# A change to a kernel

A Trainium2 kernel in raw Bass. Each change is traced through the code before it is run; then its result is given, and at the end why.

## The inputs

The reference program's inputs, by name, type and shape:

~~~text
x: float32 [64, 32, 512]
itok_B_0_15: int32 [64]
itok_Bx16_0_63: int32 [64, 16]
itok_B_207_1644: int32 [64]
itok_B_0_7: int32 [64]
L0_cond_weights: float32 [16, 32, 32]
L0_ffn_qweight: int32 [64, 512]
L0_ffn_qzeros: int32 [4, 64]
L0_ffn_scales: float16 [4, 512]
L0_ffn_bias: float16 [512]
L1_cond_Wq: float32 [4096, 512]
L1_cond_Wk: float32 [1024, 512]
L1_cond_Wv: float32 [1024, 512]
L1_cond_Wo: float32 [512, 4096]
L1_cond_q_norm_w: float32 [128]
L1_cond_k_norm_w: float32 [128]
L1_cond_k_cache: float32 [64, 32, 8, 128]
L1_cond_v_cache: float32 [64, 32, 8, 128]
L1_ffn_W_up: float32 [512, 512]
L1_ffn_gate_w: float32 [4, 512]
L1_ffn_expert_bias: float32 [4]
L1_ffn_lora_A: float32 [4, 8, 512]
L1_ffn_lora_B: float32 [4, 512, 8]
L2_cond_W: float32 [512, 512]
L2_cond_lora_A: float32 [16, 512, 16]
L2_cond_lora_B: float32 [16, 16, 512]
L2_ffn_w1q: float32 [1376, 128]
L2_ffn_a1: float32 [2, 512]
L2_ffn_b1: float32 [1376, 2]
L2_ffn_w3q: float32 [1376, 128]
L2_ffn_a3: float32 [2, 512]
L2_ffn_b3: float32 [1376, 2]
L2_ffn_w2q: float32 [512, 344]
L2_ffn_a2: float32 [2, 1376]
L2_ffn_b2: float32 [512, 2]
L3_cond_W: float32 [512, 512]
L3_cond_Wr: float32 [8, 512]
L3_cond_A: float32 [8, 16, 512]
L3_cond_B: float32 [8, 512, 16]
L3_ffn_qweight_t: int8 [512, 512]
L3_ffn_wscale: float32 [512]
L3_ffn_bias: float32 [512]
~~~

## The kernel

This version passes the check below. Parts that the changes do not touch are left out, as marked.

~~~python
from contextlib import ExitStack
import numpy as np
import concourse.bass as bass
from concourse import mybir
F32 = mybir.dt.float32
BF16 = mybir.dt.bfloat16
F16 = mybir.dt.float16
I32 = mybir.dt.int32
U32 = mybir.dt.uint32
ALU = mybir.AluOpType
ACT = mybir.ActivationFunctionType
AX = mybir.AxisListType
P = 128
B, S, HID = 64, 32, 512
KC = HID // P
GB = P // S
GROUPS = B // GB
D = 128
HQ, HK = 32, 8
REP = HQ // HK
HALVES = 2
HKH, HQH = HK // HALVES, HQ // HALVES
HT = HQH + HKH
PAGES, PSIZE, NPP = 64, 32, 16
L = NPP * PSIZE
LC = L // P
KEYS = L + S
PAGES1 = NPP + 1 - P // PSIZE
KEYS1 = PAGES1 * PSIZE
ROUNDS = HALVES * GROUPS
UNITS = GB * HKH
SCALE = 1.0 / float(np.sqrt(D))
EPS = 1e-6
NEG = -1e30
NT = (HQH + 2 * HKH) * D // 512
NQT = HT * D // 512
STEPS, STEPS1, RSTEPS = 17, 8, 8
TURNS = D // S
def blocks_turned(r, b):
    return NQT + TURNS * GB * (r - 1) + TURNS * (b + 1)
# ... lines 41 to 67 left out
ROPE_PARTS = [[(0, 12, 0)], [(12, HQH - 12, 0), (HQH, HKH, 2)]]
def make_tables(e, W, cosine, sine):
    for i, t in enumerate((cosine, sine)):
        part = lambda v: v[:, :, :].rearrange("p (s b) (h n) -> p s b h n", b=2, h=2)[:, :, i, :, :]
        e.tensor_tensor(part(W.tab), t.unsqueeze(1).unsqueeze(1).broadcast_to([P, 2, 2, D // 2]), part(W.w4), ALU.mult).then_inc(W.tab_made, 1)
def rotate(e, W, r, i, gathers=None):
    H2 = D // 2
# ... lines 75 to 78 left out
    for t0, t1 in ((0, 1), (1, 2), (2, 3)) if i == 0 else ((3, NQT),):
        a, b = 4 * t0, 4 * t1
        e.wait_ge(W.summed, NQT * r + t1)
        e.sem_inc(W.passed, 1)
        e.tensor_scalar(ss[:, a:b], ss[:, a:b], 1.0 / D, EPS, ALU.mult, ALU.add).then_inc(rstd_step, 1)
        e.wait_ge(rstd_step, powers + 1)
        e.tensor_tensor(rstd[:, a:b], ss[:, a:b], mhalf[:, a:b], ALU.pow).then_inc(rstd_step, 1)
        powers = powers + 2
        e.wait_ge(rstd_step, powers)
        e.wait_ge(W.raw_copied, NT * r + t1)
        e.tensor_tensor(raw[:, a:b, :], raw[:, a:b, :], rstd[:, a:b].unsqueeze(2).broadcast_to([P, b - a, D]), ALU.mult).then_inc(rope_step, 1)
        done = done + 1
    e.wait_ge(rope_step, done)
# ... lines 92 to 95 left out
    for a, m, t in ROPE_PARTS[i]:
        e.tensor_tensor(rot[:, a:a + m, :], raw[:, a:a + m, :], tab[:, t, :].unsqueeze(1).broadcast_to([P, m, D]), ALU.mult).then_inc(rope_step, 1)
    done = done + len(ROPE_PARTS[i])
    for half, (to, of) in enumerate(((0, H2), (H2, 0))):
# ... lines 100 to 103 left out
        for a, m, t in ROPE_PARTS[i]:
            e.tensor_tensor(tmp[:, a - h0:a - h0 + m, :], raw[:, a:a + m, of:of + H2],
                            tab[:, t + 1, to:to + H2].unsqueeze(1).broadcast_to([P, m, H2]), ALU.mult).then_inc(rope_step, 1)
        done = done + len(ROPE_PARTS[i])
        e.wait_ge(rope_step, done)
# ... lines 109 to 111 left out
def attention(nc, sb, pb, sem, wqkv, wo, o_last, dma_wqkv, dma_wo, x1T_d, tab_d, y_d, A, ident, iota, seqf, v_rows, load_beside, W):
# ... lines 113 to 119 left out
    nmax = sb("nmax", [P, 2], F32)
    rsum = sb("rsum", [P, 2], F32)
    rinv = sb("rinv", [P, 2], F32)
    p_sb = sb("p_sb", [P, 2, L], F32)
    p_last = sb("p_last", [P, 2, HKH, S], F32)
    pT = sb("pT", [P, 2, LC, P], F32)
    pT_new = sb("pT_new", [P, 2, P], F32)
    oT = sb("oT", [P, 2, HQH, P], F32)
    y_sb = sb("y_sb", [P, HID], F32)
    FROM, TURNED = 512 - KEYS1, 768
    ps_s = [pb(f"ps_s{i}", [P, 1024], F32) for i in range(2)]
    ps_pT = pb("ps_pT", [P, LC * P], F32)
    ps_oT = pb("ps_oT", [P, HKH, P], F32)
    ps_t = [pb(f"ps_t{i}", [P, 512], F32) for i in range(2)]
    scores = lambda u: ps_s[u % 2][:, FROM:FROM + KEYS]
    turned_new = lambda u: ps_s[u % 2][:, TURNED:TURNED + P]
    dma_x, dma_tab, dma_y = sem("dma_x"), sem("dma_tab"), sem("dma_y")
    dma_vn = [sem(f"dma_vn{b}") for b in range(GB)]
    v_cleared = sem("v_cleared")
    scored, masked, mask_made, exped = sem("scored"), sem("masked"), sem("mask_made"), sem("exped")
    p_turned, p_copied_a, p_copied_v = sem("p_turned"), sem("p_copied_a"), sem("p_copied_v")
    weighed, inverted, normed, o_copied = (sem(n) for n in ("weighed", "inverted", "normed", "o_copied"))
    wo_done, y_copied = sem("wo_done"), sem("y_copied")
    TURN_AT = {11: (1, 1), 12: (1, 1), 13: (1, 0), 14: (1, 1), 15: (1, 0), 0: (1, 2), 1: (1, 2), 2: (1, 1)}
    TURN_NEXT = sum(sum(TURN_AT[u]) for u in range(11, 16))
    OUT_AT = {6: (0, 2), 7: (2, 4), 8: (4, 5), 9: (5, 7), 10: (7, 8), 11: (8, 10), 12: (10, 11), 13: (11, 13), 14: (13, 14), 15: (14, 16)}
    LAST_OUT_AT = {u: (2 * u - 4, 2 * u - 2) if u < 6 else (u + 2, u + 3) for u in range(2, 14)}
    LAST_Y_AT = max(LAST_OUT_AT) + 1
    PLACE_AT = {0: (0, 1), 4: (0, 2), 8: (0, 3), 13: (1, 0)}
    bank_of = lambda t: (t + 1) % 2
    def wait(e, s, n):
        if not isinstance(n, int) or n > 0:
            e.wait_ge(s, n)
    def rounds(e, body):
        body(0)
        with e.Fori(1, ROUNDS - 1) as r:
            body(r)
        body(ROUNDS - 1)
    def pairs(e, body):
        body(0, 0)
        body(1, 1)
        with e.Fori(1, GROUPS // 2 - 1) as k:
            for i in range(2):
                body(2 * k + i, i)
        for r in range(GROUPS - 2, GROUPS + 2):
            body(r, r % 2)
        with e.Fori(GROUPS // 2 + 1, GROUPS - 1) as k:
            for i in range(2):
                body(2 * k + i, i)
        body(ROUNDS - 2, 0)
        body(ROUNDS - 1, 1)
    is_ = lambda r, n: isinstance(r, int) and r == n
    last = lambda r: is_(r, ROUNDS - 1)
    first = lambda r: is_(r, 0)
    def ahead(r, u, n):
        if u + n < UNITS:
            return r, u + n
        return None if last(r) else (r + 1, u + n - UNITS)
    with nc.Block() as block:
        @block.sync
        def _(e):
            def load_new(r, a):
                wait(e, weighed, UNITS * (r - 1) + HKH * (a + 1))
                e.wait_ge(raw_copied, NT * (r + 1))
                for h in range(HKH):
                    at = slice(h * D, h * D + D)
                    e.dma_start(v_new[S * h:S * h + S, a, at], v_raw[S * a:S * a + S, at]).then_inc(dma_vn[a], 16)
            def body(r, half, g):
                for b in range(GB):
# ... lines 189 to 195 left out
                    if b == 3 and not last(r):
                        load_new(r + 1, 0)
                    wait(e, scored, UNITS * r + HKH * (b - 1))
                    for j, page in enumerate(pages):
                        e.dma_start(k_sb[:, b % 2, j, :, :], A["kT"][bass.ds(page * HALVES + half, 1), :, :, :].rearrange("a d h s -> (a d) h s")).then_inc(dma_k[b % 2], 16)
# ... lines 201 to 221 left out
        def _(e):
            def load_w(half):
                for t in range(NT):
                    at = slice(512 * t, 512 * t + 512)
                    e.dma_start(wqkv[:, :, at], A["wqkv_w"][half][:, :, at]).then_inc(dma_wqkv, 16)
            def load_x(g, stored, r):
                for s, n in zip(W.out_xT, stored):
                    e.wait_ge(s, 16 * n)
                e.wait_ge(W.tab_made, 2 * r)
                e.dma_start(xT[:, :, :], x1T_d[bass.ds(g, 1), :, :, :].rearrange("a p k n -> (a p) k n")).then_inc(dma_x, 16)
                e.dma_start(csn[:, :, :], tab_d[bass.ds(g, 1), :, :, :].rearrange("a p k n -> (a p) k n")).then_inc(dma_tab, 16)
            def load_rows(r):
                for i in range(2):
                    e.wait_ge(dma_v[i], 16 * LC * 2 * r)
                e.tensor_copy(v_row[:, :, :], v_rows[:, bass.ds(r * (GB * LC), GB * LC)].rearrange("p (b c) -> p b c", b=GB)).then_inc(rows_ready, 1)
                e.wait_ge(rows_ready, r + 1)
            def load_v(r, b):
                wait(e, weighed, UNITS * r + HKH * (b - 1))
                e.sem_inc(passed, 1)
                for c in range(LC):
                    e.indirect_dma_start(out=v_sb[:, b % 2, c, :], out_offset=None, in_=A["v_rows_w"],
                                         in_offset=bass.IndirectOffsetOnAxis(ap=v_row[:, b, c:c + 1], axis=0)).then_inc(dma_v[b % 2], 16)
# ... lines 244 to 278 left out
        def _(e):
            def project(r, t, k0, k1):
                if k0 == 0:
# ... lines 282 to 284 left out
                    if t == 1:
                        wait(e, y_copied, r - 2)
                    if is_(r, GROUPS) and t == 0:
                        e.wait_ge(dma_wqkv, 16 * NT)
# ... lines 289 to 294 left out
            def out_product(r, i, h0, h1):
                if h0 == 0:
                    if is_(r, 0) or is_(r, GROUPS):
                        e.wait_ge(dma_wo, 32 if is_(r, GROUPS) else 16)
                    e.wait_ge(o_copied, GB * (r + 1))
                    wait(e, y_copied, r)
                    e.wait_ge(raw_copied, NT * ROUNDS if is_(r, ROUNDS - 1) or is_(r, ROUNDS - 2) else NT * (r + 3))
                for h in range(h0, h1):
                    m = e.matmul(ps_t[0][:, :], oT[:, i, h, :], wo[:, h, :], start=h == 0, stop=h == HQH - 1)
                if h1 == HQH:
                    m.then_inc(wo_done, 1)
            def score(r, u, i):
                b, h = divmod(u, HKH)
                n = UNITS * r + u
                if h == 0:
                    if first(r):
                        e.wait_ge(q_copied, NQT)
                    else:
                        e.wait_ge(q_turned, blocks_turned(r, b))
                    e.wait_ge(dma_k[b % 2], 16 * NPP * (2 * r + b // 2 + 1))
                    e.wait_ge(placed, GB * r + b + 1)
                wait(e, normed, 2 * (n - 1))
                wait(e, p_copied_v, GB * r + (u - 1) // HKH)
                q = qkT[:, b, REP * h:REP * h + REP, :].rearrange("p r s -> p (r s)")
                e.matmul(ps_s[u % 2][:, FROM:512], q, k_sb[:, b % 2, 0:PAGES1, h, :], start=True, stop=True)
                e.matmul(ps_s[u % 2][:, 512:FROM + KEYS], q, k_sb[:, b % 2, PAGES1:NPP + 1, h, :], start=True, stop=True).then_inc(scored, 1)
            def turn_p(r, u):
                b, h = divmod(u, HKH)
                n = UNITS * r + u
                e.wait_ge(normed, 2 * n + 1)
                wait(e, p_copied_a, n)
                for c in range(LC):
                    m = e.transpose(ps_pT[:, c * P:(c + 1) * P], p_sb[:, u % 2, c * P:(c + 1) * P], ident[:, :])
                if h == HKH - 1:
                    e.wait_ge(normed, 2 * n + 2)
                    m = e.transpose(turned_new(u), p_last[:, b % 2, :, :].rearrange("p h s -> p (h s)"), ident[:, :])
                m.then_inc(p_turned, 1)
            def weigh(r, u):
                b, h = divmod(u, HKH)
                n = UNITS * r + u
                if h == 0:
                    e.wait_ge(dma_v[b % 2], 16 * LC * (2 * r + b // 2 + 1))
                    wait(e, o_copied, GB * r + b)
                e.wait_ge(p_copied_a, n + 1)
                for c in range(LC):
                    m = e.matmul(ps_oT[:, h, :], v_sb[:, b % 2, c, h * D:(h + 1) * D], pT[:, u % 2, c, :], start=h == 0 and c == 0, stop=False)
                if h == HKH - 1:
                    e.wait_ge(dma_vn[b], 16 * HKH * (r + 1))
                    e.wait_ge(p_copied_v, GB * r + b + 1)
                    for a in range(HKH):
                        m = e.matmul(ps_oT[:, a, :], v_new[:, b, a * D:(a + 1) * D], pT_new[:, b % 2, :], start=False, stop=a == HKH - 1)
                m.then_inc(weighed, 1)
            def body(r, i):
                for u in range(UNITS):
                    h0, h1 = (LAST_OUT_AT if last(r) else OUT_AT).get(u, (0, 0))
                    if ahead(r, u, 2) is not None:
                        score(*ahead(r, u, 2), i if u + 2 < UNITS else 1 - i)
                    if u < NT and not last(r):
# ... lines 353 to 364 left out
            turn_p(0, 0)
            pairs(e, body)
        @block.scalar
        def _(e):
            def raw_copy(r, t):
                e.wait_ge(projected, NT * r + t + 1)
                if t == 0:
                    wait(e, rope_step, STEPS * r)
                if t < NQT:
                    e.activation(raw[:, 4 * t:4 * t + 4, :], ps_t[bank_of(t)][:, :].rearrange("p (h d) -> p h d", h=4), ACT.Copy).then_inc(raw_copied, 1)
                    e.wait_ge(raw_copied, NT * r + t + 1)
                    e.activation(ps_t[bank_of(t)][:, :], ps_t[bank_of(t)][:, :], ACT.Square).then_inc(squared, 1)
                else:
                    for a in range(GB):
                        wait(e, dma_vn[a], 16 * HKH * r)
                    e.activation(v_raw[:, :], ps_t[bank_of(t)][:, :], ACT.Copy).then_inc(raw_copied, 1)
            def exp(r, u):
                n = UNITS * r + u
                e.wait_ge(masked, n + 1)
                e.activation(scores(u), scores(u), ACT.Exp, bias=nmax[:, u % 2:u % 2 + 1], scale=-1.0,
                             accum_out=rsum[:, u % 2:u % 2 + 1]).then_inc(exped, 1)
            def copy_pT(r, u):
                n = UNITS * r + u
                e.wait_ge(p_turned, n + 1)
                wait(e, weighed, n - 1)
                e.activation(pT[:, u % 2, :, :], ps_pT[:, :].rearrange("p (c n) -> p c n", c=LC), ACT.Copy).then_inc(p_copied_a, 1)
            def copy_oT(r, b, i):
                e.wait_ge(weighed, UNITS * r + HKH * (b + 1))
                if b == 0:
                    wait(e, wo_done, r - 1)
                to = o_last if last(r) else oT[:, i, :, :]
                e.activation(to[:, :, S * b:S * b + S], ps_oT[:, :, :].rearrange("p a (h s) -> p (a h) s", h=REP), ACT.Copy).then_inc(o_copied, 1)
            def copy_y(r):
                e.wait_ge(wo_done, r + 1)
                wait(e, dma_y, 16 * r)
                e.activation(y_sb[:, :], ps_t[0][:, :], ACT.Copy).then_inc(y_copied, 1)
            def place(r, b):
                if first(r):
                    e.wait_ge(q_copied, NQT)
                else:
                    e.wait_ge(q_turned, blocks_turned(r, b))
                wait(e, scored, UNITS * r + HKH * (b - 1))
                e.activation(k_sb[:, b % 2, NPP, :, :], qkT[:, b, HQH:HT, :], ACT.Copy).then_inc(placed, 1)
            def body(r, i):
                for u in range(UNITS):
                    if u > 0 and u % HKH == 0:
                        copy_oT(r, u // HKH - 1, i)
                    elif u == 0 and not first(r):
                        copy_oT(r - 1, GB - 1, 1 - i)
                        if not is_(r, 1):
                            copy_y(r - 2)
                    if last(r) and u == LAST_Y_AT:
                        copy_y(r - 1)
                    if 1 <= u <= NT and not last(r):
                        raw_copy(r + 1, u - 1)
                    if u in PLACE_AT and not (last(r) and PLACE_AT[u][0]):
                        place(r + PLACE_AT[u][0], PLACE_AT[u][1])
                    if ahead(r, u, 2) is not None:
                        exp(*ahead(r, u, 2))
                    if ahead(r, u, 1) is not None:
                        copy_pT(*ahead(r, u, 1))
            exp(0, 0)
            exp(0, 1)
            copy_pT(0, 0)
            pairs(e, body)
            copy_oT(ROUNDS - 1, GB - 1, 1)
        @block.vector
        def _(e):
            def sums(r, t):
                e.wait_ge(squared, NQT * r + t + 1)
                if t == 0:
                    wait(e, rstd_step, RSTEPS * r)
                e.tensor_reduce(ss[:, 4 * t:4 * t + 4], ps_t[bank_of(t)][:, :].rearrange("p (h d) -> p h d", h=4), AX.X, ALU.add).then_inc(summed, 1)
            def make_mask(r, b):
                e.tensor_scalar(mask[:, b % 2, :], iota[:, :], seqf[:, bass.ds(GB * r + b, 1)], NEG, ALU.is_ge, ALU.mult).then_inc(mask_made, 1)
            def mask_next(r, u):
                b, h = divmod(u, HKH)
                if b < GB - 1 and h == 1:
                    make_mask(r, b + 1)
                elif b == GB - 1 and h == 0 and not last(r):
                    make_mask(r + 1, 0)
            def mask_scores(r, u):
                b, h = divmod(u, HKH)
                n = UNITS * r + u
                if h == 0:
                    e.wait_ge(mask_made, GB * r + b + 1)
                e.wait_ge(scored, n + 1)
                e.sem_inc(passed, 1)
                e.tensor_tensor_reduce(out=scores(u), in0=scores(u), in1=mask[:, b % 2, :], scale=-SCALE, scalar=3e38,
                                       op0=ALU.add, op1=ALU.min, accum_out=nmax[:, u % 2:u % 2 + 1]).then_inc(masked, 1)
            def norm(r, u):
                b, h = divmod(u, HKH)
                n = UNITS * r + u
                e.wait_ge(exped, n + 1)
                e.reciprocal(rinv[:, u % 2:u % 2 + 1], rsum[:, u % 2:u % 2 + 1]).then_inc(inverted, 1)
                e.wait_ge(inverted, n + 1)
                wait(e, p_turned, n - 1)
                e.tensor_scalar(p_sb[:, u % 2, :], scores(u)[:, 0:L], rinv[:, u % 2:u % 2 + 1], None, ALU.mult).then_inc(normed, 1)
                wait(e, p_turned, UNITS * r + HKH * (b - 1))
                e.tensor_scalar(p_last[:, b % 2, h, :], scores(u)[:, L:KEYS], rinv[:, u % 2:u % 2 + 1], None, ALU.mult).then_inc(normed, 1)
            def copy_pT(r, u):
                b, h = divmod(u, HKH)
                n = UNITS * r + u
                e.wait_ge(p_turned, n + 1)
                wait(e, weighed, UNITS * r + HKH * (b - 1))
                e.tensor_copy(pT_new[:, b % 2, :], turned_new(u)).then_inc(p_copied_v, 1)
            def table(r):
                e.wait_ge(dma_tab, 16 * r)
                e.wait_ge(rope_step, STEPS * r)
                make_tables(e, W, csn[:, 0, :], csn[:, 1, :])
            def turn(r, m):
                b, j = divmod(m, TURNS)
                rows, at = slice(S * b, S * b + S), slice(S * j, S * j + S)
                if m == 0:
                    e.wait_ge(rope_step, STEPS * (r + 1))
                if j == 0:
                    e.wait_ge(scored, UNITS * (r - 1) + HKH * (b + 1))
                    e.wait_ge(placed, GB * (r - 1) + b + 1)
                e.transpose(qkT[at, b, :, :], rot[rows, :, at]).then_inc(q_turned, 1)
            def turns(r, u, part):
                if u not in TURN_AT or first(r) and u < 11 or last(r) and u >= 11:
                    return
                units = range(11, u) if u >= 11 else range(u)
                m = (0 if u >= 11 else TURN_NEXT) + sum(sum(TURN_AT[v]) for v in units) + part * TURN_AT[u][0]
                for n in range(m, m + TURN_AT[u][part]):
                    turn(r + 1 if u >= 11 else r, n)
# ... lines 491 to 512 left out
MAGIC = 12582912.0
PI = float(np.pi)
C1, C2 = 6.28125, 0.0019350051879882812
C3 = 2 * PI - C1 - C2
COND_C, STATES = 32, 16
NIB = 8
XB = 4
FOLD = [("w2", (KC, HID)), ("w2t", (KC, HID)), ("b2", (2, HID)), ("b2t", (KC, 2 * P)), ("a13", (KC, P)), ("w2f", (KC, 2 * P)), ("b2f", (2, 2 * P))]
FOLDED = 2 * P
def embed(nc, sb, pb, sem, wqkv, wo, dma_wqkv, A, x1T_d, tab_d, ident, iota, dma_const, seqf, v_rows, W):
# ... lines 523 to 526 left out
    HD = D // 2
    NW, NA = KC * HID, GROUPS * HD
# ... lines 529 to 539 left out
    NB = HALVES * B * LC
# ... lines 541 to 576 left out
    MIX_PARTS = [(0, 4), (4, 10), (10, GROUPS)]
    SPREAD_AT = {1: 1, 5: 2}
    TABLE_AT = 2
    FOLD_AT = 3
    WEIGHTS_AT = {0: (0,), 1: (1,), 2: (2,), 3: (3,), 4: (4,), 5: (5,)}
    PROJECT_AT = {4: 0, 5: 1, 6: 2, 7: 3, 8: 4, 9: 5}
    PAGES_AT = {3: (0, 0), 4: (0, 1), 5: (0, 2), 6: (0, 3), 7: (1, 0), 8: (1, 1), 9: (1, 2), 10: (1, 3)}
    SUMS_AT = {7: ("w2f", "w2"), 8: ("b2f", "b2")}
    def wait(e, s, n):
        if n > 0:
            e.wait_ge(s, n)
    with nc.Block() as block:
# ... lines 589 to 592 left out
            def load(g):
                e.dma_start(xa[:, g % XB, :], A["x_w"][g]).then_inc(dma_x[g % XB], 16)
# ... lines 595 to 625 left out
        def _(e):
            def gather(part):
                for g in range(*MIX_PARTS[part]):
                    e.indirect_dma_start(out=packed[:, g, :], out_offset=None, in_=A["cond_w"],
                                         in_offset=bass.IndirectOffsetOnAxis(ap=row[:, g:g + 1], axis=0)).then_inc(dma_mix[part], 16)
# ... lines 631 to 636 left out
            for h in range(HALVES):
                e.tensor_scalar(v_rows[:, h * B * LC:(h + 1) * B * LC], btx[:, h, :], float(PSIZE * HALVES), voff[:, h:h + 1], ALU.mult, ALU.add).then_inc(rows_made, 1)
            e.tensor_copy(seqf[:], seqi).then_inc(rows_made, 1)
            gather(2)
# ... lines 641 to 656 left out
        def _(e):
            def mix(g):
                i = g % 2
                for part, (g0, _) in enumerate(MIX_PARTS):
                    if g == g0:
                        e.wait_ge(bd_ready, GB * (part + 1))
                e.wait_ge(dma_x[g % XB], 16 * (g // XB + 1))
                wait(e, mix_copied, g - 1)
                for c in range(KC):
                    m = e.matmul(ps_y[i][:, c, :], xa[:, g % XB, c * P:(c + 1) * P], bd[:, g, :], start=True, stop=True)
                m.then_inc(mixed, 1)
            def ffn(g):
                i = g % 2
                e.wait_ge(mix_copied, g + 1)
                wait(e, half_ready, g - 1)
                for c in range(KC):
                    m = e.matmul(ps_f[i][:, :], yT[:, i, c, :], wd[:, c, :], start=c == 0, stop=c == KC - 1)
                m.then_inc(ffn_done, 1)
            def turn(g):
                i = g % 2
                if g == 0:
                    e.wait_ge(dma_const, 32)
                e.wait_ge(x1_ready, g + 1)
                wait(e, x1T_copied, g - 1)
                for c in range(KC):
                    m = e.transpose(ps_x[i][:, c, :], x1[:, g % 3, c * P:(c + 1) * P], ident[:, :])
                m.then_inc(x1_turned, 1)
            def fold_down():
                e.wait_ge(dma_fold, 16 * 5)
                for k in range(KC):
                    for c in range(KC):
                        m = e.matmul(ps_wt[:, k, :], fold["w2t"][:, c, k * P:(k + 1) * P], fold["a13"][:, c, :], start=c == 0, stop=c == KC - 1)
                m.then_inc(turned_down, 1)
                for k in range(2):
                    for c in range(KC):
                        m = e.matmul(ps_bt[:, k, :], fold["b2t"][:, c, k * P:(k + 1) * P], fold["a13"][:, c, :], start=c == 0, stop=c == KC - 1)
                m.then_inc(turned_down, 1)
            def project(t):
                if t == 0:
                    e.wait_ge(x1T_copied, 1)
                    e.wait_ge(folded_a, 2)
                e.wait_ge(dma_wqkv[t], 16)
                wait(e, W.summed, t - 1)
                for k in range(KC):
                    m = e.matmul(ps_p[bank_of(t)][:, :], W.xT[:, k, :], wqkv[:, k, 512 * t:512 * t + 512], start=k == 0, stop=k == KC - 1)
                m.then_inc(W.projected, 1)
            def turn_q(t):
                e.wait_ge(W.rope_step, STEPS1 if t < 3 else STEPS)
                if t == 0:
                    e.wait_ge(W.summed, NQT)
                    e.wait_ge(W.raw_copied, NT)
                wait(e, W.q_copied, t - 1)
                for h in range(4):
                    m = e.transpose(ps_p[t % 2][:, h * P:(h + 1) * P], W.rot[:, 4 * t + h, :], ident[:, :])
                m.then_inc(W.q_turned, 1)
# ... lines 712 to 731 left out
        def _(e):
# ... lines 733 to 741 left out
            e.activation(sn, ang, ACT.Sin).then_inc(trig, 1)
            e.activation(cs, ang, ACT.Sin, scale=0.5).then_inc(trig, 1)
            e.wait_ge(trig, 2)
            e.activation(cs, cs, ACT.Square).then_inc(trig, 1)
            e.wait_ge(trig, 3)
            e.activation(cs, cs, ACT.Copy, scale=-2.0, bias=1.0).then_inc(trig, 1)
            def mix_copy(g):
                e.wait_ge(mixed, g + 1)
                wait(e, ffn_done, g - 1)
                e.activation(yT[:, g % 2, :, :], ps_y[g % 2][:, :, :], ACT.Copy).then_inc(mix_copied, 1)
            def turn_copy(g):
                to = W.xT[:, :, :] if g == 0 else x1T[:, g % 2, :, :]
                e.wait_ge(x1_turned, g + 1)
                wait(e, out_xT[g % 2], 16 * (g // 2))
                e.activation(to, ps_x[g % 2][:, :, :], ACT.Copy).then_inc(x1T_copied, 1)
                e.wait_ge(x1T_copied, g + 1)
                e.dma_start(x1T_d[g], to).then_inc(out_xT[g % 2], 16)
            def raw_copy(t):
                if t == 0:
                    e.wait_ge(rows_made, 3)
                e.wait_ge(W.projected, t + 1)
                if t < NQT:
                    e.activation(W.raw[:, 4 * t:4 * t + 4, :], ps_p[bank_of(t)][:, :].rearrange("p (h d) -> p h d", h=4), ACT.Copy).then_inc(W.raw_copied, 1)
                    e.wait_ge(W.raw_copied, t + 1)
                    e.activation(ps_p[bank_of(t)][:, :], ps_p[bank_of(t)][:, :], ACT.Square).then_inc(W.squared, 1)
                else:
                    e.activation(W.v_raw[:, :], ps_p[bank_of(t)][:, :], ACT.Copy).then_inc(W.raw_copied, 1)
            def copy_q(t):
                e.wait_ge(W.q_turned, t + 1)
                to, of = W.qkT[:, :, 4 * t:4 * t + 4, :].rearrange("p b r s -> p r b s"), ps_p[t % 2][:, :].rearrange("p (r b s) -> p r b s", r=4, b=GB)
                e.activation(to, of, ACT.Copy).then_inc(W.q_copied, 1)
            mix_copy(0)
            for g in range(GROUPS):
# ... lines 775 to 780 left out
                if g == FOLD_AT:
                    e.wait_ge(turned_down, 1)
                    e.activation(fold["w2f"][:, :, P:FOLDED], ps_wt[:, :, :], ACT.Copy, scale=0.5).then_inc(folded_a, 1)
                    e.wait_ge(turned_down, 2)
                    e.activation(fold["b2f"][:, :, P:FOLDED], ps_bt[:, :, :], ACT.Copy, scale=0.5).then_inc(folded_a, 1)
                if g == GROUPS - 1:
                    for t in range(3):
# ... lines 788 to 792 left out
            e.wait_ge(W.q_copied, NQT)
            e.activation(W.k_sb[:, 0, NPP, :, :], W.qkT[:, 0, HQH:HT, :], ACT.Copy).then_inc(W.placed, 1)
            e.activation(warm[:, :], offs[:, :], ACT.Exp)
        @block.vector
        def _(e):
            done = [0]
            def step(ins):
                done[0] += 1
                ins.then_inc(chain_v, 1)
                e.wait_ge(chain_v, done[0])
            def spread(part):
                g0, g1 = MIX_PARTS[part]
                e.wait_ge(dma_mix[part], 16 * (g1 - g0))
                for b in range(GB):
                    at = slice(S * b, S * b + S)
                    e.tensor_copy(bd[at, g0:g1, at], packed[at, g0:g1, :]).then_inc(bd_ready, 1)
            e.wait_ge(dma_c, 32)
            e.tensor_scalar(row[:, :], cond[:, :], float(COND_C), offs[:, 0:1], ALU.mult, ALU.add).then_inc(row_ready, 1)
            e.wait_ge(dma_a, 16 * 2)
            step(e.tensor_copy(posf[:], posi[:]))
# ... lines 813 to 827 left out
            step(e.tensor_tensor(diff, qw, zz, ALU.subtract))
            e.tensor_tensor(wd[:], diff, sc, ALU.mult).then_inc(deq, 1)
            e.wait_ge(W.dma_bt, 16)
            e.tensor_scalar(W.bt[:, :], W.bt[:, :], 0, PAGES - 1, ALU.max, ALU.min).then_inc(W.bt_bounded, 1)
            e.wait_ge(dma_w4, 16)
            minus_sine = W.w4[:, :, :].rearrange("p (s b) d -> p s b d", b=2)[:, :, 1, 0:HD]
            e.tensor_scalar(minus_sine, minus_sine, -1.0, None, ALU.mult).then_inc(minus, 1)
            for g in range(GROUPS):
                i = g % 2
# ... lines 837 to 840 left out
                e.wait_ge(sum_ready, g + 1)
                wait(e, x1_turned, g - 2)
                e.tensor_tensor(x1[:, g % 3, :], xa[:, g % XB, :], s16[:, i, :], ALU.add).then_inc(x1_ready, 1)
                if g == TABLE_AT:
# ... lines 845 to 859 left out
HF = 1376
HC = HF // 4
LR = 2
E3, R3 = 8, 16
SPLITS = 3
TR0 = GB * R2
UX = HC + LR
UCH = [(0, P), (P, P), (2 * P, UX - 2 * P)]
BF = mybir.dt.bfloat16
I8 = mybir.dt.int8
QMAX = 127.0
I_STEPS = GROUPS // 2
BESIDE = [("gz", (KC, E1 + E1 * R1)), ("wup", (KC, HID)), ("lb1", (HID,)), ("w2f", (KC, FOLDED)), ("bmask", (P,)),
          ("w1q", (HF,)), ("w3q", (HF,)), ("b1x", (HF,)), ("b3x", (HF,)), ("wra", (KC, E3 + E3 * R3)), ("ebias", (E1,)), ("iota8", (E3,)), ("part_of", (2 * SPLITS - 2,))]
AFTER = [("a2", (LR, HF)), ("w2x", (len(UCH), HID)), ("w3", (KC, HID)), ("b3", (HID,))]
def inside(region, names):
    flat, views, at = region[:, :, :].rearrange("p k n -> p (k n)"), {}, 0
    for name, shape in names:
        n = int(np.prod(shape))
        v = flat[:, at:at + n]
        views[name] = v.rearrange("p (k n) -> p k n", k=shape[0]) if len(shape) == 2 else v
        at += n
    return views
def tail(nc, sb, pb, sem, there, wo, o_last, dma_beside, A, x1T_d, y_d, out_d, ident):
    w = {}
    loads = []
    after = inside(wo, AFTER)
    def weight(name, shape, dt=F32):
        if name in there:
            return there[name]
        if name in after:
            w[name] = after[name]
            loads.append(name)
            return w[name]
        w[name] = sb("c_" + name, shape, dt)
        loads.append(name)
        return w[name]
# ... lines 897 to 921 left out
    def two(name, shape, dt=F32):
        return [sb(f"c_{name}{p}", shape, dt) for p in range(2)]
# ... lines 924 to 948 left out
    bank = [[pb(f"c_ps{p}{i}", [P, 512], F32) for i in range(4)] for p in range(2)]
    def four(t):
        return t[:, :].rearrange("p (k n) -> p k n", k=KC)
# ... lines 952 to 958 left out
    AFTER_OUT = [n for n in loads if n in after]
    AT_ONCE = [n for n in loads if n not in after and n != "idx2"]
    dma_after, o_done, o_copied = sem("c_dma_after"), sem("c_o_done"), sem("c_o_copied")
# ... lines 962 to 969 left out
    with nc.Block() as block:
        both = (0, 1)
        row = lambda d, i: d[bass.ds(i, 1), :, :].rearrange("a p n -> (a p) n")
        @block.sync
        def _(e):
            e.dma_start(idx2[:, :], A["c_idx2"]).then_inc(dma_idx, 16)
            e.wait_ge(dma_idx, 16)
            def load_y(k, p):
                e.dma_start(a[p][:, :], row(y_d, 2 * k + p)).then_inc(dma_y[p], 16)
                e.dma_start(yin[p][:, :], row(y_d, 2 * k + p + GROUPS)).then_inc(dma_yb[p], 16)
            def load(k, p):
                g = 2 * k + p
                e.dma_start(four(x1[p]), x1T_d[bass.ds(g, 1), :, :, :].rearrange("a p k n -> (a p) k n")).then_inc(dma_x1[p], 16)
                for b in range(GB):
                    c = e.value_load(idx2[0:1, bass.ds(g * GB + b, 1)], min_val=0, max_val=15)
                    e.dma_start(A2g[p][:, :, R2 * b:R2 * b + R2], A["c_lora_a"][bass.ds(c, 1), :, :, :].rearrange("a p k r -> (a p) k r")).then_inc(dma_ab[p], 16)
                    e.dma_start(B2g[p][R2 * b:R2 * b + R2, :], A["b2f"][bass.ds(c, 1), :, :].rearrange("a r n -> (a r) n")).then_inc(dma_ab[p], 16)
# ... lines 987 to 991 left out
            e.sem_inc(stored[0], 16)
            e.wait_ge(o_copied, 1)
            e.dma_start(y_d[ROUNDS - 1, :, :], outb[1][:, :]).then_inc(stored[1], 16)
            def store(k, p):
                e.wait_ge(event["out_ready"], 2 * k + p + 1)
                e.dma_start(row(out_d, 2 * k + p), outb[p][:, :]).then_inc(stored[p], 16)
# ... lines 998 to 1024 left out
        def _(e):
            for p in both:
                e.dma_start(A2g[p][:, :, TR0:P], A["c_w2f"][:, :, P + TR0:FOLDED]).then_inc(dma_low, 16)
            for n in AT_ONCE:
                e.dma_start(w[n][:], A["c_" + n]).then_inc(dma_w, 16)
            e.wait_ge(o_done, 1)
            for n in AFTER_OUT:
                e.dma_start(w[n], A["c_" + n]).then_inc(dma_after, 16)
        @block.tensor
        def _(e):
            def out_product(h0, h1):
                for h in range(h0, h1):
                    m = e.matmul(bank[1][3][:, :], o_last[:, h, :], wo[:, h, :], start=h == 0, stop=h == HQH - 1)
                if h1 == HQH:
                    m.then_inc(o_done, 1)
            def turn4(k, p, src, ready, done, id_=ident, to=None):
                e.wait_ge(event[ready], 2 * k + p + 1)
                for c in range(KC):
                    m = e.transpose(four(bank[p][0])[:, c, :] if to is None else to[:, c, :], src[p][:, c * P:(c + 1) * P], id_[:, :])
                m.then_inc(event[done], 1)
            def product(p, weights, n, b, lhs, start=True, stop=True, at=0):
                for c in range(KC):
                    m = e.matmul(bank[p][b][:, at:at + n], lhs[:, c, :], weights[:, c, :], start=start and c == 0, stop=stop and c == KC - 1)
                return m
            def turned_product(to, weights, parts, rhs, start=True, stop=True):
                for j in range(KC):
                    for c in range(parts):
                        m = e.matmul(four(to)[:, j, :], weights[:, c, j * P:(j + 1) * P], rhs[:, c, :],
                                     start=start and j == 0 and c == 0, stop=stop and j == KC - 1 and c == parts - 1)
                return m
            def turn_a(k, p):
                if not first(k):
                    e.wait_ge(silued, 8 * (k - 1) + 4 + p + 1)
                turn4(k, p, a, "a_sum", "a_turned")
            def gate_logits(k, p):
                e.wait_ge(event["a_copied"], 2 * k + p + 1)
                if not first(k):
                    e.wait_ge(silued, 8 * (k - 1) + 6 + p + 1)
                product(p, gz, E1 + E1 * R1, 2, aT[p]).then_inc(event["z_done"], 1)
            def up(k, p):
                if not first(k):
                    e.wait_ge(multiplied, 8 * (k - 1) + 4 + p + 1)
                turned_product(bank[p][1], wup, KC, aT[p], stop=False)
            def delta(k):
                for p in both:
                    e.wait_ge(event["z_masked"], 2 * k + p + 1)
                    e.transpose(bank[p][0][0:E1 * R1, 0:P], zm[p][:, :], ident[:, :]).then_inc(event["z_turned"], 1)
                for p in both:
                    e.wait_ge(event["z_copied"], 2 * k + p + 1)
                    turned_product(bank[p][1], lb1[:, :].unsqueeze(1), 1, zmT[p][:, :].unsqueeze(1), start=False).then_inc(event["delta"], 1)
            def states(k, p):
                e.wait_ge(event["x2_ready"], 2 * k + p + 1)
                e.wait_ge(dma_ab[p], 16 * 2 * GB * (k + 1))
                if first(k):
                    e.wait_ge(dma_low, 32)
                for c in range(KC):
                    m = e.matmul(bank[p][2][:, 0:P], A2g[p][:, c, :], four(x2[p])[:, c, :], start=c == 0, stop=c == KC - 1)
                m.then_inc(event["xr_done"], 1)
                for c in range(KC):
                    e.matmul(bank[p][1][:, 0:P], w2f[:, c, 0:P], four(x2[p])[:, c, :], start=c == 0, stop=False)
            def states_end(k):
                for p in both:
                    e.wait_ge(event["xr_masked"], 2 * k + p + 1)
                    e.matmul(bank[p][2][:, P:2 * P], B2g[p][:, P:FOLDED], xrm[p][:, :], start=True, stop=True).then_inc(event["t_done"], 1)
                    e.matmul(bank[p][1][:, 0:P], B2g[p][:, 0:P], xrm[p][:, :], start=False, stop=True).then_inc(event["c_done"], 1)
            def quantised(k, p):
                e.wait_ge(event["q_ready"], 2 * k + p + 1)
                e.transpose(bank[p][0][:, 0:P], isc[p][:, 0:1].broadcast_to([P, P]), ident[:, :])
                turn4(k, p, qb, "q_ready", "q_turned", identb, four(bank[p][3][:, 0:256].bitcast(BF)))
            def last_product(k, p):
                e.wait_ge(event["qT_copied"], 2 * k + p + 1)
                turned_product(bank[p][3], qwb, KC, qT[p]).then_inc(event["d_done"], 1)
# ... lines 1097 to 1182 left out
        def _(e):
            def copy(k, p, to, of, ready, done, func=ACT.Copy, **more):
                e.wait_ge(event[ready], 2 * k + p + 1)
                e.activation(to, of, func, **more).then_inc(event[done], 1)
            def turned_a(k):
                for p in both:
                    copy(k, p, aT[p][:, :, :], four(bank[p][0]), "a_turned", "a_copied")
            def turned_z(k):
                for p in both:
                    copy(k, p, zmT[p][0:E1 * R1, :], bank[p][0][0:E1 * R1, 0:P], "z_turned", "z_copied")
            def state(k):
                for p in both:
                    copy(k, p, sT[p][:, :], bank[p][1][:, 0:P], "c_done", "c_copied")
            def quantised(k, p):
                copy(k, p, qT[p][:, :, :], four(bank[p][3][:, 0:256].bitcast(BF)), "q_turned", "qT_copied")
                copy(k, p, iscT[p][:, :], bank[p][0][:, 0:P], "q_turned", "isc_copied")
            def body(k, more=True):
# ... lines 1200 to 1207 left out
                for p in both:
                    e.wait_ge(event["us_turned"], 2 * k + p + 1)
                    e.activation(usT[p][:, 0:2, :], four(bank[p][0])[:, 0:2, :], ACT.Copy)
                    e.activation(usT[p][0:UCH[2][1], 2, :], four(bank[p][0])[0:UCH[2][1], 2, :], ACT.Copy).then_inc(event["usT_copied"], 1)
                for p in both:
                    copy(k, p, ex[p][:, :], dm[p][:, :], "diff_ready", "exp_ready", ACT.Exp)
# ... lines 1214 to 1225 left out
            e.wait_ge(o_done, 1)
            e.activation(outb[1][:, :], bank[1][3][:, :], ACT.Copy).then_inc(o_copied, 1)
            turned_z(0)
            state(0)
# ... lines 1230 to 1234 left out
        def _(e):
# ... lines 1236 to 1244 left out
            HEAD, CH = 26, 50
            done = [0]
            def step(ins):
                done[0] = done[0] + 1
                ins.then_inc(chain, 1)
                e.wait_ge(chain, done[0])
                e.sem_inc(passed, 1)
            def sum_halves(k):
                for p in both:
                    e.wait_ge(dma_y[p], 16 * (k + 1))
                    e.wait_ge(dma_yb[p], 16 * (k + 1))
                    e.tensor_tensor(a[p][:, :], a[p][:, :], yin[p][:, :], ALU.add).then_inc(event["a_sum"], 1)
            def route(k):
                for p in both:
                    e.wait_ge(event["z_done"], 2 * k + p + 1)
                    step(e.tensor_tensor(lg[p][:, 0:E1], bank[p][2][:, 0:E1], ebias[:, :], ALU.add))
                    step(e.max(mx[p][:, :], lg[p][:, :]))
                    step(e.max_index(ix[p][:, :], mx[p][:, :], lg[p][:, :]))
                    step(e.tensor_copy(ixf[p][:, :], ix[p][:, :]))
                    step(e.tensor_scalar(oh[p][:, 0:E1], iota8[:, 0:E1], ixf[p][:, 0:1], None, ALU.is_equal))
                    e.tensor_tensor(zm[p][:, :].rearrange("p (e r) -> p e r", e=E1), bank[p][2][:, E1:E1 + E1 * R1].rearrange("p (e r) -> p e r", e=E1),
                                    oh[p][:, 0:E1].unsqueeze(2).broadcast_to([P, E1, R1]), ALU.mult).then_inc(event["z_masked"], 1)
            def second(k, p):
                e.wait_ge(event["delta"], 2 * k + p + 1)
                e.wait_ge(dma_x1[p], 16 * (k + 1))
                e.tensor_tensor(x2[p][:, :], x1[p][:, :], bank[p][1][:, :], ALU.add).then_inc(event["x2_ready"], 1)
            def mask_states(k, p):
                e.wait_ge(event["xr_done"], 2 * k + p + 1)
                e.tensor_tensor(xrm[p][:, :], bank[p][2][:, 0:P], bmask[:, :], ALU.mult).then_inc(event["xr_masked"], 1)
            def split_low_rank(k, p):
                e.wait_ge(event["t_done"], 2 * k + p + 1)
                own = slice(TR0, P)
                part = lambda n: part_of[own, SPLITS - 1 + n:SPLITS + n]
                t = bank[p][2][own, P:2 * P]
                step(e.tensor_copy(ts[p][own, :], t))
                step(e.scalar_tensor_tensor(td[p][own, :], ts[p][own, :], part(0), t, ALU.mult, ALU.add))
                step(e.tensor_copy(ts[p][own, :], td[p][own, :]))
                step(e.scalar_tensor_tensor(td[p][own, :], ts[p][own, :], part(1), td[p][own, :], ALU.mult, ALU.add))
                e.tensor_copy(ts[p][own, :], td[p][own, :]).then_inc(event["t_split"], 1)
            def gate(k):
                for j in range(4):
                    for p in both:
                        n = 8 * k + 2 * j + p + 1
                        at = slice(j * HC, (j + 1) * HC)
                        e.wait_ge(silued, n)
                        e.tensor_tensor(u[p][:, at], sg[p][:, j % 2, :], bank[p][2 * (j % 2) + 1][:, 0:HC], ALU.mult).then_inc(multiplied, 1)
                        e.wait_ge(multiplied, n)
                        if j:
# ... lines 1293 to 1302 left out
            def third(k):
# ... lines 1304 to 1317 left out
                for p in both:
# ... lines 1319 to 1325 left out
                    e.scalar_tensor_tensor(gx[p][:, :, :], bank[p][2][:, E3:E3 + E3 * R3].rearrange("p (e r) -> p e r", e=E3), 2.0,
                                           oh[p][:, :].unsqueeze(2).broadcast_to([P, E3, R3]), ALU.mult, ALU.mult).then_inc(event["g_ready"], 1)
            def quantise(k, p):
                e.wait_ge(event["c3_copied"], 2 * k + p + 1)
                step(e.tensor_reduce(amax[p][:, :], cc[p][:, :], AX.X, ALU.max, apply_absolute_value=True))
                step(e.tensor_scalar(isc[p][:, :], amax[p][:, :], 1.0 / QMAX, None, ALU.mult))
                step(e.tensor_scalar(amax[p][:, :], isc[p][:, :], 1e-12, None, ALU.max))
                step(e.reciprocal(inv[p][:, :], amax[p][:, :]))
                step(e.tensor_scalar(qf[p][:, :], cc[p][:, :], inv[p][:, 0:1], MAGIC, ALU.mult, ALU.add))
                step(e.tensor_scalar(qf[p][:, :], qf[p][:, :], -MAGIC, QMAX, ALU.add, ALU.min))
                e.tensor_scalar(qb[p][:, :], qf[p][:, :], -QMAX, None, ALU.max).then_inc(event["q_ready"], 1)
            def rescale(k, p):
                e.wait_ge(event["d_done"], 2 * k + p + 1)
                e.wait_ge(event["isc_copied"], 2 * k + p + 1)
                for c in range(KC):
                    m = e.scalar_tensor_tensor(four(qf[p])[:, c, :], four(bank[p][3])[:, c, :], wsc[:, c:c + 1], iscT[p][:, :], ALU.mult, ALU.mult)
                m.then_inc(event["d_scaled"], 1)
            def output(k, p):
                e.wait_ge(event["d_scaled"], 2 * k + p + 1)
                e.wait_ge(event["x3_biased"], 2 * k + p + 1)
                e.wait_ge(stored[p], 16 * (k + 1))
                e.tensor_tensor(outb[p][:, :], qf[p][:, :], xb[p][:, :], ALU.add).then_inc(event["out_ready"], 1)
# ... lines 1348 to 1372 left out
            def split(b, parts):
                for i in range(SPLITS - 1):
                    step(e.tensor_copy(parts[:, :], b))
                    step(e.scalar_tensor_tensor(b, parts[:, :], part_of[:, i:i + 1], b, ALU.mult, ALU.add))
                e.tensor_copy(parts[:, :], b).then_inc(setup, 1)
# ... lines 1378 to 1402 left out
def program(nc, A, out):
    x1T_d = nc.dram_tensor("x1T_scratch", (GROUPS, P, KC, P), F32, kind="Internal").ap()
    tab_d = nc.dram_tensor("rope_scratch", (GROUPS, P, 2, D // 2), F32, kind="Internal").ap()
    y_d = nc.dram_tensor("y_scratch", (ROUNDS, P, HID), F32, kind="Internal").ap()
    A = dict(A)
    A["c_w2f"] = nc.dram_tensor("fold_scratch", (P, KC, FOLDED), F32, kind="Internal").ap()
    A["b2f"] = nc.dram_tensor("fold_b_scratch", (STATES, R2, FOLDED), F32, kind="Internal").ap()
    def tools(ctx):
        return (lambda n, s, d: ctx.enter_context(nc.sbuf_tensor(n, s, d)),
                lambda n, s, d: ctx.enter_context(nc.psum_tensor(n, s, d)))
    with ExitStack() as whole:
        sem = lambda n: whole.enter_context(nc.semaphore(n))
# ... lines 1415 to 1420 left out
        with ExitStack() as both:
# ... lines 1422 to 1426 left out
            def load_beside(e):
                for n, _ in BESIDE:
                    e.dma_start(there[n], A["c_" + n]).then_inc(dma_beside, 16)
            dma_tiles, dma_wqkv, dma_wo = [sem(f"dma_wqkv{t}") for t in range(NT)], sem("dma_wqkv_1"), sem("dma_wo")
            with ExitStack() as round_0:
                W = Shared(tools(round_0)[0], sem)
# ... lines 1433 to 1441 left out
def chunks(m):
    k, n = m.shape
    return m.reshape(k // P, P, n).transpose(1, 0, 2)
def rows(v, n=P):
    return np.broadcast_to(v, (n,) + v.shape)
def laid_out(i):
# ... lines 1448 to 1469 left out
    a["seq_all"] = rows(np.tile(seq, HALVES))
# ... lines 1471 to 1493 left out
    blocks = lambda m: np.concatenate([np.zeros((TR0, m.shape[1]), np.float32), np.tile(m, (SPLITS * SPLITS, 1)),
# ... lines 1495 to 1513 left out
def kernel(**inputs):
    import concourse.bacc as bacc
    from concourse.bass_utils import run_bass_kernel_spmd
    nc = bacc.Bacc("TRN2", target_bir_lowering=False, num_devices=1)
    arrays = laid_out({n: np.asarray(v) for n, v in inputs.items()})
    A = {n: nc.dram_tensor("in_" + n, v.shape, mybir.dt.from_np(v.dtype), kind="ExternalInput").ap() for n, v in arrays.items()}
    out = nc.dram_tensor("out", (GROUPS, P, HID), F32, kind="ExternalOutput").ap()
    program(nc, A, out)
    r = run_bass_kernel_spmd(nc, [{"in_" + n: v for n, v in arrays.items()}], core_ids=[0])
    return np.ascontiguousarray(r.results[0]["out"].reshape(GROUPS, P, KC, P).transpose(0, 3, 2, 1)).reshape(B, S, HID)
~~~

## The check

Each version is built for the chip and then run in the instruction-level simulator with its race detector on. The run must end, and the outputs must be finite and agree with the reference within bounds. A version can fail by a data race, a semaphore race, a deadlock, NaN or inf, wrong values, a read of memory that it has not written, or a refusal by the build. The simulator fills memory that was never written with NaN and refuses most reads of bytes that still belong to an earlier tile.

## Change 1, to the kernel above

~~~diff
--- before.py
+++ after.py
@@ -138,7 +138,7 @@
     v_cleared = sem("v_cleared")
     scored, masked, mask_made, exped = sem("scored"), sem("masked"), sem("mask_made"), sem("exped")
     p_turned, p_copied_a, p_copied_v = sem("p_turned"), sem("p_copied_a"), sem("p_copied_v")
-    weighed, inverted, normed, o_copied = (sem(n) for n in ("weighed", "inverted", "normed", "o_copied"))
+    weighed, inverted, normed, new_normed, o_copied = (sem(n) for n in ("weighed", "inverted", "normed", "new_normed", "o_copied"))
     wo_done, y_copied = sem("wo_done"), sem("y_copied")
     TURN_AT = {11: (1, 1), 12: (1, 1), 13: (1, 0), 14: (1, 1), 15: (1, 0), 0: (1, 2), 1: (1, 2), 2: (1, 1)}
     TURN_NEXT = sum(sum(TURN_AT[u]) for u in range(11, 16))
@@ -313,7 +313,8 @@
                         e.wait_ge(q_turned, blocks_turned(r, b))
                     e.wait_ge(dma_k[b % 2], 16 * NPP * (2 * r + b // 2 + 1))
                     e.wait_ge(placed, GB * r + b + 1)
-                wait(e, normed, 2 * (n - 1))
+                wait(e, normed, n - 1)
+                wait(e, new_normed, n - 1)
                 wait(e, p_copied_v, GB * r + (u - 1) // HKH)
                 q = qkT[:, b, REP * h:REP * h + REP, :].rearrange("p r s -> p (r s)")
                 e.matmul(ps_s[u % 2][:, FROM:512], q, k_sb[:, b % 2, 0:PAGES1, h, :], start=True, stop=True)
@@ -321,12 +322,12 @@
             def turn_p(r, u):
                 b, h = divmod(u, HKH)
                 n = UNITS * r + u
-                e.wait_ge(normed, 2 * n + 1)
+                e.wait_ge(normed, n + 1)
                 wait(e, p_copied_a, n)
                 for c in range(LC):
                     m = e.transpose(ps_pT[:, c * P:(c + 1) * P], p_sb[:, u % 2, c * P:(c + 1) * P], ident[:, :])
                 if h == HKH - 1:
-                    e.wait_ge(normed, 2 * n + 2)
+                    e.wait_ge(new_normed, n + 1)
                     m = e.transpose(turned_new(u), p_last[:, b % 2, :, :].rearrange("p h s -> p (h s)"), ident[:, :])
                 m.then_inc(p_turned, 1)
             def weigh(r, u):
@@ -383,6 +384,11 @@
                 e.wait_ge(masked, n + 1)
                 e.activation(scores(u), scores(u), ACT.Exp, bias=nmax[:, u % 2:u % 2 + 1], scale=-1.0,
                              accum_out=rsum[:, u % 2:u % 2 + 1]).then_inc(exped, 1)
+            def scale_p(r, u):
+                n = UNITS * r + u
+                e.wait_ge(inverted, n + 1)
+                wait(e, p_turned, n - 1)
+                e.activation(p_sb[:, u % 2, :], scores(u)[:, 0:L], ACT.Copy, scale=rinv[:, u % 2:u % 2 + 1]).then_inc(normed, 1)
             def copy_pT(r, u):
                 n = UNITS * r + u
                 e.wait_ge(p_turned, n + 1)
@@ -423,8 +429,12 @@
                         exp(*ahead(r, u, 2))
                     if ahead(r, u, 1) is not None:
                         copy_pT(*ahead(r, u, 1))
+                    if ahead(r, u, 2) is not None:
+                        scale_p(*ahead(r, u, 2))
             exp(0, 0)
+            scale_p(0, 0)
             exp(0, 1)
+            scale_p(0, 1)
             copy_pT(0, 0)
             pairs(e, body)
             copy_oT(ROUNDS - 1, GB - 1, 1)
@@ -458,10 +468,8 @@
                 e.wait_ge(exped, n + 1)
                 e.reciprocal(rinv[:, u % 2:u % 2 + 1], rsum[:, u % 2:u % 2 + 1]).then_inc(inverted, 1)
                 e.wait_ge(inverted, n + 1)
-                wait(e, p_turned, n - 1)
-                e.tensor_scalar(p_sb[:, u % 2, :], scores(u)[:, 0:L], rinv[:, u % 2:u % 2 + 1], None, ALU.mult).then_inc(normed, 1)
                 wait(e, p_turned, UNITS * r + HKH * (b - 1))
-                e.tensor_scalar(p_last[:, b % 2, h, :], scores(u)[:, L:KEYS], rinv[:, u % 2:u % 2 + 1], None, ALU.mult).then_inc(normed, 1)
+                e.tensor_scalar(p_last[:, b % 2, h, :], scores(u)[:, L:KEYS], rinv[:, u % 2:u % 2 + 1], None, ALU.mult).then_inc(new_normed, 1)
             def copy_pT(r, u):
                 b, h = divmod(u, HKH)
                 n = UNITS * r + u
~~~

### Trace

1. The diff, hunk by hunk.
 - Semaphores: `new_normed` is added beside `normed`.
 - `score`: one wait of `2 * (n - 1)` becomes two waits of `n - 1`, guarding `ps_s[u % 2]`.
 - `turn_p`: waits become `normed` n + 1 and `new_normed` n + 1, guarding `p_sb` and `p_last`.
 - Scalar: new `scale_p` reads `scores(u)[:, 0:L]` and `rinv`, writes `p_sb`, increments `normed`.
 - Scalar order: `scale_p` goes last in each unit of `body`, and twice into the prologue.
 - Vector `norm`: loses the `p_sb` write and its `p_turned` n - 1 wait; the `p_last` write increments `new_normed`.

2. Semaphore arithmetic. Formerly unit n gave `normed` two increments on one engine. Now `normed` is incremented only by `scale_p` and `new_normed` only by `norm`, once per unit each. Unit 0 gives 1 and 1; unit 511 (ROUNDS 32, UNITS 16) gives 512 and 512. Each semaphore has a single incrementing engine, so a wait has one meaning. The printed `normed` waits are those in `score` and `turn_p`, and all are converted.

3. Does `score` still overwrite safely? For n = 2 it waits for 1 and 1, so unit 0, the previous user of `ps_s[0]`, has both readers done. For n = 17 both counts are 16, covering unit 15; for n = 511 they are 510, covering unit 509. Both halves of the old guard survive in `wait(e, normed, n - 1)` and `wait(e, new_normed, n - 1)`.

4. Does `turn_p` read finished data? At unit 0 it needs `normed` 1, which is `scale_p(0, 0)` complete. At unit 3 it also needs `new_normed` 4, so the four `p_last` slices h = 0..3 are written. The transpose into `turned_new(3)` then follows both readers of that tile's second bank.

5. `p_sb` reuse: may `scale_p` overwrite data still being turned? At n = 2 it waits for `p_turned` 1, so unit 0 has left `p_sb[0]`. At n = 511 it waits for 510, so unit 509 is done. The wait removed from `norm` went along with the write.

6. `rinv` now crosses engines. `scale_p` waits for `inverted` n + 1, which the reciprocal itself increments. Could the reciprocal of unit n + 2 overwrite `rinv[u % 2]` early? It waits for `exped` n + 3. That exp waits for `masked` n + 3, which waits for `scored` n + 3, and score n + 2 waits for `normed` n + 1, the end of `scale_p(n)`. The chain is complete. The same chain holds the next exp's `rsum` write behind the old reciprocal through `new_normed`.

7. Is the scaled copy legal? The operand is `rinv[:, u % 2:u % 2 + 1]`, a [128, 1] fp32 SBUF value, with PSUM input and fp32 SBUF output. The Trainium skill's ScalarE page gives `func(scale * in + bias)` with scale as an immediate or per-partition pointer. The 512 input columns are within its PSUM free limit. Value: rinv times exp, as before.

8. Read after write of the exponentials: exp writes `scores(u)` in place on scalar, and `scale_p` waits for `inverted` n + 1, which follows `exped` n + 1. So the in-place result has landed before either reader starts.

9. Deadlock over the scalar's order. Prologue: exp 0, then `scale_p` 0 waits for `inverted` 1, which needs only `exped` 1 and the preceding vector work. `scale_p` 1 similarly needs `inverted` 2 before `copy_pT(0, 0)`. In `body` at u = 0, scalar runs exp 2, `copy_pT` 1, `scale_p` 2; turn 1 needs `normed` 2, already issued. In the last round u = 13 is the last to call `scale_p`, for unit 15, and `ahead` stops it thereafter. The order of `norm` calls in the vector body and its prologue is in left-out lines, so no cycle can be shown or excluded there; the printed lines contain none.

10. Which PSUM banks do the two normalising instructions touch? PAGES1 = 16 + 1 - 4 = 13, KEYS1 = 416, FROM = 512 - 416 = 96, KEYS = 544. So `scores(u)` is columns 96 to 640 of a 1024-column fp32 tile, that is, two 512-column banks. `scale_p` reads columns 96 to 608: 416 in the first bank and 96 (512 to 608) in the second. The vector's `p_last` instruction reads columns 608 to 640, all in the second bank. Both use all 128 partitions.

11. Is there an order between those two reads? Unit 0: the vector increments `inverted` to 1. Scalar passes `e.wait_ge(inverted, n + 1)` and starts `scale_p(0, 0)`; vector passes its own `e.wait_ge(inverted, n + 1)` and starts `p_last`. Neither waits for the other: `scale_p` increments `normed`, which vector does not wait on here, and `p_last` increments `new_normed`, which scalar does not wait on. At n = 2, `p_turned` 1 is wanted by scalar only, and it orders nothing between the pair. At n = 511, scalar wants `p_turned` 510 and vector 16·31 + 4·2 = 504, again no mutual order. Previously both reads sat on vector, one after the other.

12. Does reading disjoint columns excuse it? The Trainium skill's PSUM page counts two different engines in the same bank and quadrant at once as a `PSUM_COLLISION`, ScalarE reads with VectorE reads included, disjoint columns included, and says colliding readers mostly get wrong data. No memory value is overwritten here, so a detector looking only for writes would see nothing; the bank rule is nevertheless broken on every unit.

13. Other banks for the new scalar read: PE transposes into `ps_pT`, a separate tile, and `score(n + 1)` uses the other `ps_s` tile. Vector's `copy_pT` of `turned_new(u)` follows `p_turned`, hence `scale_p(u)`, and the next score there waits for `p_copied_v`. These stay ordered.

14. Weighing: counts, buffer reuse and operands close. What remains is the unordered pair in the second bank of `ps_s[u % 2]`, scalar on columns 512 to 608 and vector on 608 to 640, released by the same increment from the first unit on. The hidden vector ordering is a lesser uncertainty. The forecast is a PSUM bank conflict, with doubt because both accesses are reads.

Verdict before the run: it fails with a data race (chance of passing: 36 in 100).

### Result

The version failed with a data race.

~~~text
PsumBankConflict: PSUM bank conflict (core 0): Activation READ(ps_s0) and the earlier DVE READ(ps_s0) both use PSUM bank 1, partitions 0-31, and nothing orders them: the earlier instruction is DVE instruction #97 and engine Activation is only synchronized with DVE instructions through #96.
Prior Instruction I-12622 : DVE TensorScalarPtr wait:S[inverted]>=1 out=[dt.float32@p_last_set:[[256, 128], [1, 32]]] in=[dt.float32@ps_s0_set+608:[[1024, 128], [1, 32]], dt.float32@rinv_set:[[2, 128], [1, 1]]] op0=AluOpType.mult reverse0=False op1=AluOpType.bypass reverse1=False apply_transpose=False is_tensor_scalar_addr=False is_scalar_tensor_tensor=False is_tensor_tensor_scan=False negate_second_output=False  update:S[new_normed]++1
Current Instruction I-10205 : ACT Activation wait:S[inverted]>=1 out=[dt.float32@p_sb_set:[[1024, 128], [1, 512]]] in=[dt.float32@ps_s0_set+96:[[1024, 128], [1, 512]], 0, dt.float32@rinv_set:[[2, 128], [1, 1]], 0] func=ActivationFunctionType.Copy  update:S[normed]++1
~~~

## Trying a fix

Step 11 found this fault. `scale_p(0, 0)` reads columns 96 to 608 and DVE #97 reads `ps_s0_set+608`; both pass `inverted` >= 1, while Activation knows DVE only through #96. Waiting for `new_normed` in `scale_p` orders the pair without giving the vector queue a wait on later scalar work.

~~~diff
--- before.py
+++ after.py
@@ -388,4 +388,5 @@
                 n = UNITS * r + u
                 e.wait_ge(inverted, n + 1)
+                e.wait_ge(new_normed, n + 1)
                 wait(e, p_turned, n - 1)
                 e.activation(p_sb[:, u % 2, :], scores(u)[:, 0:L], ACT.Copy, scale=rinv[:, u % 2:u % 2 + 1]).then_inc(normed, 1)
~~~

Unit n's `p_last` read now completes before `scale_p` starts, and `score` n + 2 still waits for both readers. The count is n + 1, one increment per `norm`. The new risk is a cycle, but after `inverted` the vector needs only `p_turned` of a block at least four units back, which never depends on this `scale_p`. Left-out vector ordering, and a fault hidden behind the first unit, leave moderate doubt. Chance of passing: 87 in 100.

The patched version passed the check.

The run confirms that waiting for `new_normed` n + 1 in `scale_p` removes the bank 1 conflict that the check reported, and that this wait brings no deadlock; the patched version was not run on a chip. The patch cures the fault and keeps the scaling on the scalar engine. It gives up the overlap of the two normalising reads of a unit. The kept `inverted` wait is now redundant, since the `p_last` instruction follows it on the vector engine.

## Why change 1 failed

The rule is PSUM's, from the Trainium skill's PSUM page: two different engines must not use one bank and quadrant at once, reads against reads included. Before the change both reads stood on the vector engine in `norm`, one after the other, so the rule, which is for two different engines, did not apply to the pair.

A chip could give wrong data, if the two reads overlap in time. This kernel was not run on a chip.

The trace in hindsight. Steps 10 and 11 decided it, and both hold: they give the meeting of the two column ranges in the second bank and the missing order from unit 0 on. The doubt of steps 12 and 14, whether the checker counts a read against a read, is settled: it does. Step 9 left the deadlock question to left-out vector lines. The patched version ran to its end, which settles that question for its own order of waits; they are stronger than the failing version's.

To carry over. When one of two PSUM accesses moves from one engine to another, map both to banks (512 fp32 columns) and 32-partition quadrants. Where they share a bank and a quadrant, look for a wait that orders the two engines, even where both only read and their columns are disjoint.
